# A change to a kernel

A Trainium2 kernel in raw Bass. Each change is traced through the code before it is run; then its result is given, and at the end why.

## The inputs

From the reference program:

~~~python
kernel_name = 'mk_early_fusion_d1_tok_img1024_r4_28f49a'
~~~

The reference program's inputs, by name, type and shape:

~~~text
x: float32 [8, 1024, 256, 4]
txt: float32 [8, 32, 256]
L0_tok_conv_w: float32 [1024, 4]
L0_tok_conv_b: float32 [1024]
L0_tok_read: float32 [4]
L0_attn_Wq: float32 [256, 256]
L0_attn_bq: float32 [256]
L0_attn_Wk: float32 [256, 256]
L0_attn_bk: float32 [256]
L0_attn_Wv: float32 [256, 256]
L0_attn_bv: float32 [256]
L0_attn_Wo: float32 [256, 256]
L0_attn_bo: float32 [256]
L0_attn_m: float32 [16]
L0_ffn_Wg: float32 [8, 256]
L0_ffn_W1: float32 [8, 256, 1024]
L0_ffn_b1: float32 [8, 1024]
L0_ffn_W2: float32 [8, 1024, 256]
L0_ffn_b2: float32 [8, 256]
~~~

## The kernel

This version passes the check below. Parts that the changes do not touch are left out, as marked.

~~~python
from contextlib import ExitStack
import concourse.bass as bass
from concourse import mybir
F32 = mybir.dt.float32
F32R = mybir.dt.float32r
BF16 = mybir.dt.bfloat16
I32 = mybir.dt.int32
U32 = mybir.dt.uint32
ALU = mybir.AluOpType
ACT = mybir.ActivationFunctionType
X = mybir.AxisListType.X
P = 128
B, TI, D, DV = 8, 1024, 256, 4
TX = 32
S = TI + TX
TOK = B * S
# ... lines 17 to 21 left out
E, H = 8, 1024
CAP = int(round(2 * TOK * 1.05 / E))
NT = TI // P
CT = 4
CW = CT * P
UNITS = NT // 2 + 1
SR = 111
ST = 20
SL = SR * ST
CC = 4
NCH = ST // CC
N2 = CC * SR
# ... lines 34 to 39 stand in the diff
        return value
# ... lines 41 to 49 stand in the diff
    def sb(name, shape, dt=F32):
        return ctx.enter_context(nc.sbuf_tensor(name, shape, dt))
    def sem(name):
        return ctx.enter_context(nc.semaphore(name))
    ones_bf = sb("ones_bf", [P, P], BF16)
    before_bf = sb("before_bf", [P, P], BF16)
    head_of = sb("head_of", [HEADS, D])
    value_of = sb("value_of", [DV, P])
    feat_of = sb("feat_of", [P, 32])
    block_mask = sb("block_mask", [P, P])
    rank = sb("rank", [P, NT + 1, E])
    valid = sb("valid", [P, 2 * E * (NT + 1)])
    no_reset = sb("no_reset", [P, 2 * E, NT + 2])
# ... lines 63 to 68 stand in the diff
    bqk_rows = sb("bqk_rows", [P, 2 * D])
    bo_rows = sb("bo_rows", [P, D])
    bv_rows = sb("bv_rows", [P, D])
    wg_in = sb("wg_in", [E, D])
    wgT = sb("wgT", [P, FB, 32])
    conv_in = sb("conv_in", [P, CBS, KC])
    conv_b_in = sb("conv_b_in", [CBS, P])
    read_in = sb("read_in", [DV, 1])
    m_in = sb("m_in", [HEADS, 1])
    read_col = sb("read_col", [P, 1])
    conv_col = sb("conv_col", [P, CBS, KC])
    conv_mat = sb("conv_mat", [P, CBS, KC, 32])
# ... lines 81 to 87 left out
    h_out = sb("h_out", [P, NT + 1, D])
# ... lines 89 to 104 left out
    eps = sb("eps", [P, 1])
    stats = sb("stats", [P, 2, NT + 1, 6])
    mean_var = sb("mean_var", [P, 2, NT + 1, 2])
# ... lines 108 to 122 left out
    place = sb("place", [P, 2 * E, NT + 1])
# ... lines 124 to 174 left out
    xf_ready = sem("xf_ready")
# ... lines 176 to 187 left out
    scattered = sem("scattered")
    out_stored = sem("out_stored")
# ... lines 190 to 192 left out
    def t_bank(dst, u):
        if dst is xfT:
            return ps_t[(u + 1) % 2]
        if dst is qT:
# ... lines 197 to 201 left out
    def loop(eng, body):
        body(0, True, False, 0)
        with eng.Fori(0, B - 1) as i:
            body(i + 1, True, True, i)
        body(B, False, True, B - 1)
    @block.sync
    def _(sp):
        normed_value, copied_value = sp.alloc_register("normed_value"), sp.alloc_register("copied_value")
        x4 = x.rearrange("b (c i p) d v -> (b c) p i (d v)", c=2, i=CT, p=P)
        def load_x(b, c, waits):
            if waits:
                sp.wait_ge(x_turned, 16 * (b - 1) + 8 * (c + 1))
            sp.dma_start(x_in[:, CT * c:CT * (c + 1), :],
                         x4[bass.ds(b * 2 + c, 1), :, :, :].rearrange("a p i n -> p (a i) n")
                         ).then_inc(x_loaded[c], 16)
        load_x(0, 0, False)
        for dst, src in (
            (wqk[:, :, 0:D], Wq.rearrange("(b p) n -> p b n", p=P)),
            (wqk[:, :, D:2 * D], Wk.rearrange("(b p) n -> p b n", p=P)),
            (wv[:], Wv.rearrange("(b p) n -> p b n", p=P)),
            (wo[:], Wo.rearrange("(b p) n -> p b n", p=P)),
            (bqk_rows[:, 0:D], bq.rearrange("(a n) -> a n", a=1).to_broadcast([P, D])),
            (bqk_rows[:, D:2 * D], bk.rearrange("(a n) -> a n", a=1).to_broadcast([P, D])),
            (bo_rows[:], bo.rearrange("(a n) -> a n", a=1).to_broadcast([P, D])),
            (bv_rows[:], bv.rearrange("(a n) -> a n", a=1).to_broadcast([P, D])),
            (wg_in[:], Wg),
            (conv_in[:], conv_w.rearrange("(b p) k -> p b k", p=P)),
            (conv_b_in[:], conv_b.rearrange("(b p) -> b p", p=P)),
            (read_in[:], read.rearrange("(v a) -> v a", a=1)),
            (m_in[:], m.rearrange("(v a) -> v a", a=1)),
        ):
            sp.dma_start(dst, src).then_inc(params_in, 16)
        sp.wait_ge(params_in, 16 * N_PARAM)
        def load_txt(b, waits):
            if waits:
                normed = in_register(sp, normed_value, UNITS * b)
                copied = in_register(sp, copied_value, 3 * b)
                sp.wait_ge(params_in, 16 * N_PARAM)
                sp.wait_ge(xln_ready, normed)
# ... lines 241 to 247 stand in the diff
                sp.dma_start(dst[bass.ds(b * S + c * CW, CW), :].rearrange("(i p) n -> p i n", p=P),
                             src[:, CT * c:CT * (c + 1), :]).then_inc(stored, 16)
            sp.wait_ge(ready, UNITS * b + UNITS)
            sp.dma_start(dst[bass.ds(b * S + TI, TX), :], src[0:TX, NT, :]).then_inc(stored, 16)
        load_x(0, 1, False)
        load_txt(0, False)
        for c in range(2):
            load_x(1, c, True)
        load_txt(1, True)
# ... lines 257 to 267 stand in the diff
                for (at, n, w), src in zip(W_AT, (W1, W2)):
                    sp.dma_start(x_in[:].rearrange("p i n -> p (i n)")[:, at:at + n * w].rearrange("p (b n) -> p b n", b=n),
                                 src[0:1, :, :].rearrange("a (b p) n -> p (a b) n", p=P)
                                 ).then_inc(keep["w1_loaded" if src is W1 else "w2_loaded"], 16)
        sp.wait_ge(out_stored, 16 * 3 * B)
        sp.wait_ge(xf_stored, 16 * 3 * B + 16)
    @block.gpsimd
    def _(pool):
        pool_value = pool.alloc_register("pool_value")
        n = [0]
        def step(ins, wait=True):
            n[0] += 1
            ins.then_inc(const_step, 1)
            if wait:
                pool.wait_ge(const_step, n[0])
        def keep_where(t, pattern, base, mult, op, fill=0.0):
            step(pool.affine_select(out=t, in_=t, compare_op=op, fill=fill, base=base, pattern=pattern,
# ... lines 285 to 291 stand in the diff
        step(pool.memset(xT[0][:, :, 0:KC - 1], 0.0))
        for t, v in ((head_of, 1.0), (value_of, 1.0)):
            step(pool.memset(t[:], v))
        keep_where(ident[:], [[-1, P]], 0, 1, ALU.not_equal, 1.0)
        keep_where(before_bf[:], [[1, P]], -1, -1, ALU.is_ge)
        keep_where(head_of[:], [[1, D]], 0, -HD, ALU.is_ge)
        keep_where(head_of[:], [[-1, D]], HD - 1, HD, ALU.is_ge)
        v3 = value_of[:].rearrange("v (a b) -> v a b", b=DV)
        keep_where(v3, [[0, P // DV], [-1, DV]], 0, 1, ALU.is_equal)
        keep_where(feat_of[:], [[-DV, 32]], 0, 1, ALU.is_ge)
        keep_where(feat_of[:], [[DV, 32]], DV - 1, -1, ALU.is_ge)
        step(pool.memset(valid[:].rearrange("p (k i) -> p k i", i=NT + 1)[TX:2 * TX, :, NT], 0.0))
        step(pool.memset(valid[:].rearrange("p (k i) -> p k i", i=NT + 1)[2 * TX:P, :, NT], 0.0))
        step(pool.memset(no_reset[:, :, 0:1], 0.0))
        step(pool.memset(bad_row[:, 1, :], float(CAP - 1)))
        step(pool.memset(bad_row[TX:2 * TX, :, NT:NT + 1], float(FAR)))
        step(pool.memset(bad_row[2 * TX:P, :, NT:NT + 1], float(FAR)))
        step(pool.memset(empty_slots[:, :, 0:1], float(FAR)))
        pool.memset(xf[:, 0, 0:1], 0.0).then_inc(xf_stored, 16)
        pool.iota(token_id[:], [[P, NT + 1]], base=0, channel_multiplier=1,
                  allow_small_or_imprecise_dtypes=True).then_inc(const_ready, 1)
# ... lines 313 to 318 stand in the diff
            if waits:
                pool.wait_ge(xf_ready, UNITS * b)
                pool.wait_ge(out_stored, 16 * 3 * b)
            for t0, t1 in ((0, CT), (CT, NT)):
                bc = bo_rows[:].rearrange("p (a n) -> p a n", a=1).to_broadcast([P, t1 - t0, D])
                pool.tensor_tensor(h_out[:, t0:t1, :], h[:, t0:t1, :], bc, ALU.add).then_inc(base_ready, 1)
            pool.tensor_tensor(h_out[0:TX, NT, :], h[0:TX, NT, :], bo_rows[0:TX, :], ALU.add
                               ).then_inc(base_ready, 1)
        def scatter(b):
            ready = in_register(pool, pool_value, b + 1)
            pool.wait_ge(const_ready, 1)
            pool.wait_ge(slots_ready, ready)
            for t in range(NT + 1):
                for k, tab in enumerate((tab_first, tab_second)):
                    pool.indirect_dma_start(
                        tab, bass.IndirectOffsetOnAxis(slot_i[:, k, t:t + 1].bitcast(U32), 0),
                        entry[:, k, t, :], None, bounds_check=E * SL - 1, oob_is_err=False,
                    ).then_inc(scattered, 16)
        def sum_k(b, tiles):
            for i in tiles:
# ... lines 339 to 345 left out
                    pool.tensor_copy(k_sum[:], k_n[:, 0, :]).then_inc(k_summed, 1)
                else:
                    pool.wait_ge(k_summed, (NT + 1) * b + i)
                    pool.tensor_tensor(k_sum[0:r, :], k_sum[0:r, :], k_n[0:r, i, :], ALU.add
                                       ).then_inc(k_summed, 1)
        def body(b, lag):
            sum_k(b - 1, range(CT, NT + 1))
            if lag:
                scatter(b - 2)
            residual(b, True)
            pool.wait_ge(kv_done, b)
            sum_k(b, range(CT))
# ... lines 358 to 371 stand in the diff
        act.activation(m_col[:], m_col[:], ACT.Exp, scale=-1.0).then_inc(setup_a, 1)
        act.wait_ge(setup_v, 5)
        act.activation(head_scale[:], head_scale[:], ACT.Exp, scale=-LOG_S).then_inc(setup_a, 1)
        def body(b, front, back, i):
            def root(n, c, measured, done, bb):
                tiles = slice(0, CT) if c == 0 else slice(CT, NT + 1)
                act.wait_ge(measured, 2 * bb + c + 1)
                act.activation(std[:, n, tiles], mean_var[:, n, tiles, 1], ACT.Sqrt, bias=eps[:, 0:1]).then_inc(done, 1)
            def x_blocks(*blocks):
                for g in blocks:
                    c = g // 8
# ... lines 383 to 392 left out
            def from_turned(dst, u, turned, ready, bb, per=UNITS):
                act.wait_ge(turned, per * bb + u + 1)
                if u < UNITS - 1:
                    act.copy(dst[:, :, 2 * u * P:(2 * u + 2) * P],
                             t_bank(dst, u)[:, 0:4 * P].rearrange("p (f t) -> p f t", f=FB)).then_inc(ready, 1)
                else:
                    act.copy(dst[:, :, NT * P:NT * P + TX],
                             t_bank(dst, u)[:, 0:2 * TX].rearrange("p (f t) -> p f t", f=FB)).then_inc(ready, 1)
# ... lines 401 to 492 left out
    def _(dve):
# ... lines 494 to 501 left out
        dve.tensor_scalar(m_col[:], m_col[:], 1.0, None, ALU.add).then_inc(setup_v, 1)
# ... lines 503 to 506 left out
        dve.tensor_scalar(conv_b_col[:], conv_b_col[:], read_col[:, 0:1], None, ALU.mult).then_inc(setup_v, 1)
        dve.tensor_scalar(conv_col[:], conv_in[:], read_col[:, 0:1], None, ALU.mult).then_inc(setup_v, 1)
# ... lines 509 to 511 left out
        dve.tensor_tensor(
# ... lines 513 to 515 left out
            ALU.mult).then_inc(setup_v, 1)
        dve.wait_ge(setup_mm, 4)
        dve.tensor_copy(h_bias[:], ps[1][:, 0:FB]).then_inc(setup_v, 1)
        dve.memset(place[:], 0.0).then_inc(counts_taken, 1)
        dve.wait_ge(setup_a, 2)
        def body(b, front, back, it):
# ... lines 522 to 532 left out
            def measure(n, c, src, done):
# ... lines 534 to 539 left out
                for t in tiles_of(c):
                    r = P if t < NT else TX
                    ins = dve.bn_aggr(mean_var[0:r, n, t, :], stats[0:r, n, t, :])
                ins.then_inc(done, 1)
            def center(n, c, bb, src, dst, std_done, ready):
# ... lines 545 to 549 left out
                for t in tiles:
                    r = P if t < NT else TX
                    ins = dve.tensor_scalar(dst[0:r, t, :], src[0:r, t, :], mean_var[0:r, n, t, 0:1],
                                            rstd[0:r, n, t:t + 1], ALU.subtract, ALU.mult)
# ... lines 554 to 565 left out
            def take_qk(t):
# ... lines 567 to 571 left out
                dve.tensor_tensor(qk[0:r, t % 3, :], bank[0:r, :], bqk_rows[0:r, :], ALU.add).then_inc(qk_taken, 1)
            def sum_squares(t):
                r = P if t < NT else TX
                dve.wait_ge(qk_squared, (NT + 1) * b + t + 1)
                dve.tensor_reduce(qk_ss[0:r, t % 3, :], qk_sq[0:r, t % 2, :].rearrange("p (h d) -> p h d", d=HD),
                                  X, ALU.add).then_inc(qk_summed, 1)
            def norm_qk(t):
# ... lines 579 to 586 left out
                for lo, dst in ((0, q_n), (1, k_n)):
# ... lines 588 to 590 left out
                    ins = dve.tensor_tensor(dst[0:r, t, :].rearrange("p (h d) -> p h d", d=HD),
                                            qk[0:r, t % 3, D * lo:D * lo + D].rearrange("p (h d) -> p h d", d=HD),
                                            inv.to_broadcast([r, HEADS, HD]), ALU.mult)
                ins.then_inc(qk_normed, 1)
            def out_rows(*pairs):
# ... lines 596 to 598 left out
                for u in pairs:
# ... lines 600 to 602 left out
                    dst = h_out[0:r, tiles, :].rearrange("p t n -> p (t n)")
                    dve.tensor_tensor(dst, ps_w[u % 2][0:r, 0:w], dst, ALU.add).then_inc(out_taken, 1)
            def measure_out(c):
                dve.wait_ge(out_taken, UNITS * (b - 1) + (2 if c == 0 else UNITS))
                measure(1, c, h_out, out_measured)
            def center_out(c):
                if c == 0:
                    dve.wait_ge(xf_stored, 16 * 3 * (b - 1) + 16)
                center(1, c, b - 1, h_out, xf, out_std, xf_ready)
            def kv_out():
                dve.wait_ge(kv_done, b)
                for f in range(FB):
                    ins = dve.scalar_tensor_tensor(out=kvT[:, f, :], in0=ps_w[0][:, f * P:(f + 1) * P],
                                                   scalar=head_scale[:, f:f + 1], in1=block_mask[:],
                                                   op0=ALU.mult, op1=ALU.mult)
                ins.then_inc(kv_ready, 1)
            W = NT + 1
            def wide(t):
                return t.rearrange("p (i a) -> p i a", a=1).to_broadcast([P, W, E])
# ... lines 622 to 631 left out
            def weights():
                dve.wait_ge(exp_done, b)
                v = step(dve.tensor_reduce(den[:], ex[:], X, ALU.add))
# ... lines 635 to 637 left out
                return step(dve.tensor_tensor(gate[:], ex[:], wide(top[:]), ALU.mult))
            def choose(k, v):
# ... lines 640 to 644 left out
                v = step(dve.tensor_tensor(same[:], same[:], rank[:], ALU.mult))
# ... lines 646 to 651 left out
                if k == 0:
                    return step(dve.scalar_tensor_tensor(out=gate[:], in0=hot[:, 0, :, :].rearrange("p e i -> p i e"),
                                                         scalar=-4.0, in1=gate[:], op0=ALU.mult, op1=ALU.add))
                dve.tensor_tensor(hot_bf[:], hot[:].rearrange("p k e i -> p (k e i)"), valid[:], ALU.mult
                                  ).then_inc(hot_ready, 1)
            def places():
                n = 2 * E * W
                dve.wait_ge(counts_done, b)
                v = step(dve.tensor_copy(runs[:, :, 1:], ps_c[:, n:2 * n].rearrange("p (k i) -> p k i", i=W)))
                then(v)
                v = step(dve.tensor_tensor_scan(ahead[:].rearrange("p k i -> p (k i)"),
                                                no_reset[:].rearrange("p k i -> p (k i)"),
                                                runs[:].rearrange("p k i -> p (k i)"), 0.0, ALU.mult, ALU.add))
                then(v)
                v = dve.tensor_tensor(place[:], ps_c[:, 0:n].rearrange("p (k i) -> p k i", i=W),
                                      ahead[:, :, 0:W], ALU.add)
                v.then_inc(counts_taken, 1)
            def slots():
                step(dve.tensor_copy(runs[:, :, 0:1], ahead[:, :, W:W + 1]))
                dve.wait_ge(counts_taken, b + 1)
                v = step(dve.tensor_tensor(place[:].rearrange("p k i -> p (k i)"), place[:].rearrange("p k i -> p (k i)"),
                                           hot_bf[:], ALU.mult))
                then(v)
                v = step(dve.tensor_reduce(count[:], place[:].rearrange("p (k e) i -> p k i e", k=2), X, ALU.add))
                then(v)
                v = step(dve.tensor_scalar(slot[:], count[:], float(CAP), float(FAR), ALU.is_ge, ALU.mult))
                then(v)
                v = step(dve.tensor_tensor(slot[:], slot[:], bad_row[:], ALU.add))
                v = step(dve.tensor_scalar(chosen_rank[:], chosen_rank[:], -float(SL), float(E * SL), ALU.mult, ALU.add))
# ... lines 681 to 687 stand in the diff
                    step(dve.tensor_copy(entry[:, k, :, 0], token_id[:]))
                v = step(dve.tensor_copy(entry[:, :, :, 1], best[:]))
                then(v)
                dve.tensor_scalar(token_id[:], token_id[:], float(S), None, ALU.add).then_inc(slots_ready, 1)
            if front:
                dve.wait_ge(xT_ready, 16 * b + 8)
                if back:
                    dve.wait_ge(conv_done, 4 * b)
                dve.tensor_copy(xT[1][:, :, 0:KC - 1], xT[0][:, :, CW:CW + KC - 1]).then_inc(halo_ready, 1)
            if back:
                kv_out()
            if front:
# ... lines 700 to 715 left out
            if back:
                out_rows(0, 1)
                measure_out(0)
                out_rows(2)
                center_out(0)
                out_rows(3, 4)
# ... lines 722 to 759 left out
        dve.wait_ge(slots_ready, B)
        dve.tensor_copy(taken[:], runs[:, 0:E, 0])
    @block.tensor
    def _(pe):
# ... lines 764 to 782 left out
        def body(b, front, back, it):
            W = NT + 1
# ... lines 785 to 794 left out
            def taps(c, f, between):
# ... lines 796 to 799 left out
                elif (c, f) == (0, 1):
                    if back:
                        pe.wait_ge(qk_taken, W * b)
                elif (c, f) == (1, 0):
                    pe.wait_ge(hT_ready, 4 * b + 1)
                    pe.wait_ge(halo_ready, b + 1)
                elif back:
# ... lines 807 to 816 left out
            def turn_pair(src, dst, u, turned, feature_rows=False):
                bank = t_bank(dst, u)
# ... lines 819 to 828 left out
            def turn_q(bb, u, free):
                for s, v in free:
                    pe.wait_ge(s, v)
                normed = W * bb + (2 * u + 2 if u < UNITS - 1 else W)
# ... lines 833 to 837 left out
            def add_A(bb, tiles, first, last):
                for t in tiles:
                    r = P if t < NT else TX
                    for f in range(FB):
                        ins = pe.matmul(ps_a[:, f * D:(f + 1) * D], xln[0:r, t, f * P:(f + 1) * P], k_n[0:r, t, :],
                                        start=(first and t == 0 and f == 0), stop=(last and t == NT),
# ... lines 844 to 857 left out
            def turn_xln(u):
                normed = UNITS * b + u + 1
                if u == UNITS - 1:
                    normed = in_register(pe, normed_value, normed)
                    copied = in_register(pe, pe_value, UNITS * b + 3)
# ... lines 863 to 866 left out
                else:
                    pe.wait_ge(xlnT_ready, copied)
                turn_pair(xln, xlnT, u, xln_turned)
            def qk_tile(t):
# ... lines 871 to 874 left out
                elif t == 1:
                    if back:
                        pe.wait_ge(M_ready, b)
                elif t < CT:
                    pe.wait_ge(qk_taken, W * b + t - 1)
                elif t == 4 or t == 5:
                    if back:
                        pe.wait_ge(out_taken, UNITS * b - 5 + t)
                    else:
                        pe.wait_ge(qk_taken, W * b + (4 if t == 4 else 3))
                else:
                    pe.wait_ge(qk_taken, W * b + t - 1)
# ... lines 887 to 890 left out
            def kv():
                pe.wait_ge(A_ready, b)
                pe.wait_ge(k_summed, W * b)
                pe.wait_ge(qk_taken, W * b - 1)
# ... lines 895 to 900 left out
            def fold():
# ... lines 902 to 904 left out
                else:
                    pe.wait_ge(qk_taken, W * b)
# ... lines 907 to 909 left out
            def attend(u):
# ... lines 911 to 914 left out
                if u < 2:
                    if front:
                        pe.wait_ge(qk_taken, W * b + 3 + u)
# ... lines 918 to 925 left out
            def turn_xf(u):
                bb = b - 1
                normed, copied = UNITS * bb + u + 1, UNITS * bb + u - 1
                if u == UNITS - 1:
                    normed = in_register(pe, normed_value, normed)
                    copied = in_register(pe, pe_value, copied)
                    pe.wait_ge(const_ready, 1)
                pe.wait_ge(xf_ready, normed)
# ... lines 934 to 936 left out
                else:
                    pe.wait_ge(xfT_ready, copied)
# ... lines 939 to 955 left out
            def counts():
                n = 2 * E * W
# ... lines 958 to 1015 left out
                if back:
                    turn_q(b, 0, [(xfT_ready, UNITS * b - 1)])
                    turn_q(b, 1, [(xfT_ready, UNITS * b)])
                    pe.wait_ge(A_ready, b)
                else:
                    turn_q(b, 0, [(xlnT_ready, UNITS * b + UNITS)])
                    turn_q(b, 1, [(xlnT_ready, UNITS * b + 4)])
                add_A(b, range(CT), True, False)
                qk_tile(8)
            if back:
                counts()
        loop(pe, body)
# ... lines 1028 to 1034 stand in the diff
        return ctx.enter_context(nc.sbuf_tensor(name, shape, dt))
    def sem(name):
        return ctx.enter_context(nc.semaphore(name))
    first = sb("first", [SR, E, ST, 2])
    second = sb("second", [SR, E, ST, 2])
# ... lines 1040 to 1045 stand in the diff
    w1_in, w2_in = (keep["x_in"][:].rearrange("p i n -> p (i n)")[:, at:at + n * w].rearrange("p (b n) -> p b n", b=n)
                    for at, n, w in W_AT)
    w1_hi, w1_lo = (sb(f"w1_{n}", [P, FB, H], F32R) for n in ("hi", "lo"))
    w2_hi, w2_lo = (sb(f"w2_{n}", [P, MB, D], F32R) for n in ("hi", "lo"))
    b1_col, b1_next = sb("b1_col", [P, MB]), sb("b1_next", [P, MB])
    b2_col = sb("b2_col", [P, FB])
    xg = sb("xg", [SR, CC, D])
    x_hi, x_lo = (sb(f"x_{n}", [P, FB, N2], F32R) for n in ("hi", "lo"))
    g = sb("g", [P, 4, N2])
# ... lines 1055 to 1060 stand in the diff
    t_step = sem("t_step")
    slots_no = sem("slots_no")
    plan_ready = sem("plan_ready")
    take_loaded = sem("take_loaded")
    give_loaded = sem("give_loaded")
    w1_loaded, w2_loaded = keep["w1_loaded"], keep["w2_loaded"]
    b1_loaded = sem("b1_loaded")
    b1_taken = sem("b1_taken")
    b2_loaded = sem("b2_loaded")
    w1_high = sem("w1_high")
    w2_high = sem("w2_high")
    w1_split = sem("w1_split")
    w2_split = sem("w2_split")
    gathered = sem("gathered")
    x_turned = sem("x_turned2")
    x_halves = sem("x_halves")
    x_split = sem("x_split")
    h_done = sem("h_done")
    gelu_done = sem("gelu_done")
    g_high = sem("g_high")
    g_split = sem("g_split")
    y_done = sem("y_done")
    yT_ready = sem("yT_ready")
# ... lines 1084 to 1090 stand in the diff
        def load_w1(e):
            sp.wait_ge(w1_split, MB * e)
            sp.dma_start(w1_in, W1[bass.ds(e, 1), :, :].rearrange("a (b p) n -> p (a b) n", p=P)
                         ).then_inc(w1_loaded, 16)
        def load_w2(e):
            sp.wait_ge(w2_split, MB * e)
            sp.dma_start(w2_in, W2[bass.ds(e, 1), :, :].rearrange("a (b p) n -> p (a b) n", p=P)
                         ).then_inc(w2_loaded, 16)
        def load_b1(e):
            sp.dma_start(b1_next[:], b1[bass.ds(e, 1), :].rearrange("a (m p) -> p (a m)", p=P),
                         allow_slow_non_contiguous=True).then_inc(b1_loaded, 16)
        def load_b2(e):
            sp.dma_start(b2_col[:], b2[bass.ds(e, 1), :].rearrange("a (m p) -> p (a m)", p=P),
                         allow_slow_non_contiguous=True).then_inc(b2_loaded, 16)
        def load_take(c):
            sp.dma_start(take[:], plan[:, bass.ds(c, 1), 0, :].rearrange("p a i -> p (a i)")
                         ).then_inc(take_loaded, 16)
        def load_give(c, first):
            if not first:
                sp.wait_ge(added, 64 * c)
            sp.dma_start(give[:], plan[:, bass.ds(c, 1), 1:3, :].rearrange("p a k i -> p (a k) i")
                         ).then_inc(give_loaded, 16)
        def expert(e, first=False, last=False):
            if not last:
                load_w1(e + 1)
                sp.wait_ge(b1_taken, e + 1)
                load_b1(e + 1)
            for j in range(NCH):
                c = NCH * e + j
                if not (last and j == NCH - 1):
                    sp.wait_ge(gathered, 64 * (c + 1))
                    load_take(c + 1)
                if j == 0:
# ... lines 1124 to 1130 stand in the diff
            sp.dma_start(dst[:].rearrange("p e i w -> p e (i w)"),
                         tab.rearrange("(e p i) w -> p e (i w)", e=E, p=SR)).then_inc(tables_in, 16)
        load_b1(0)
        sp.wait_ge(plan_ready, 1)
        load_take(0)
        expert(0, first=True)
# ... lines 1137 to 1147 stand in the diff
            pool.wait_ge(slots_no, 1)
            pool.wait_ge(take_loaded, loaded)
            for i in range(CC):
                pool.indirect_dma_start(xg[:, i, :], None, rows,
                                        bass.IndirectOffsetOnAxis(take[:, i:i + 1].bitcast(U32), 0)
                                        ).then_inc(gathered, 16)
        def add(c):
            loaded = in_register(pool, loaded_value, 16 * (c + 1))
            weighed = in_register(pool, weighed_value, 2 * (c + 1))
            before = in_register(pool, before_value, 64 * c)
            pool.wait_ge(slots_no, 1)
            pool.wait_ge(give_loaded, loaded)
            pool.wait_ge(y_ready, weighed)
# ... lines 1161 to 1182 stand in the diff
            for m in range(MB):
                act.wait_ge(h_done, MB * c + m + 1)
                if not (first and m < 4):
                    act.wait_ge(g_split, MB * c + m - 3)
                act.activation(g[:, m % 4, :], ps_h[m % 3][:, 0:N2], ACT.Gelu, bias=b1_col[:, m:m + 1]
                               ).then_inc(gelu_done, 1)
            act.wait_ge(y_done, c + 1)
            if not first:
                act.wait_ge(y_turned, 2 * c)
            for f in range(FB):
                ins = act.activation(yT[:, f, :], ps_y[f][:, 0:N2], ACT.Identity, bias=b2_col[:, f:f + 1])
            ins.then_inc(yT_ready, 1)
        body(0, True)
        with act.Fori(1, NG) as c:
# ... lines 1197 to 1203 stand in the diff
                          ALU.is_lt).then_inc(t_step, 1)
        dve.wait_ge(t_step, 1)
        dve.wait_ge(tables_in, 32)
        for w in range(2):
            dve.copy_predicated(second[:, :, :, w], is_first[:], first[:, :, :, w]).then_inc(t_step, 1)
        dve.wait_ge(t_step, 3)
# ... lines 1210 to 1216 stand in the diff
        def split_w1(e, m):
            cols = slice(m * P, (m + 1) * P)
            if m == 0:
                dve.wait_ge(w1_loaded, 16 * (e + 1))
            dve.tensor_copy(w1_hi[:, :, cols], w1_in[:, :, cols]).then_inc(w1_high, 1)
            dve.wait_ge(w1_high, MB * e + m + 1)
            dve.tensor_tensor(w1_lo[:, :, cols], w1_in[:, :, cols], w1_hi[:, :, cols].bitcast(F32), ALU.subtract
                              ).then_inc(w1_split, 1)
        def split_w2(e, m):
            if m == 0:
                dve.wait_ge(w2_loaded, 16 * (e + 1))
            dve.tensor_copy(w2_hi[:, m, :], w2_in[:, m, :]).then_inc(w2_high, 1)
            dve.wait_ge(w2_high, MB * e + m + 1)
            dve.tensor_tensor(w2_lo[:, m, :], w2_in[:, m, :], w2_hi[:, m, :].bitcast(F32), ALU.subtract
                              ).then_inc(w2_split, 1)
        def take_b1(e):
            dve.wait_ge(b1_loaded, 16 * (e + 1))
            dve.tensor_copy(b1_col[:], b1_next[:]).then_inc(b1_taken, 1)
        def split_x(c):
            for f in range(FB):
                dve.wait_ge(x_turned, 2 * c + f + 1)
                dve.tensor_copy(x_hi[:, f, :], ps_x[f][:, 0:N2]).then_inc(x_halves, 1)
            dve.wait_ge(x_halves, 2 * c + 2)
            for f in range(FB):
# ... lines 1241 to 1255 stand in the diff
                dve.wait_ge(y_done, c)
            for m in range(MB):
                if start:
                    split_w2(e, m)
                dve.wait_ge(gelu_done, MB * c + m + 1)
                dve.tensor_copy(g_hi[:, m, :], g[:, m % 4, :]).then_inc(g_high, 1)
                dve.wait_ge(g_high, MB * c + m + 1)
                dve.tensor_tensor(g_lo[:, m, :], g[:, m % 4, :], g_hi[:, m, :].bitcast(F32), ALU.subtract
                                  ).then_inc(g_split, 1)
                if m in (2, 5) and not first:
                    weigh(c - 1, m // 3)
                if end and not last:
                    dve.wait_ge(h_done, MB * c + m + 1)
                    split_w1(e + 1, m)
                if m == 5 and start:
                    dve.wait_ge(b2_loaded, 16 * (e + 1))
            if last:
                return
            dve.wait_ge(h_done, MB * (c + 1))
            if end:
                take_b1(e + 1)
            split_x(c + 1)
        def expert(e, first=False, last=False):
            chunk(NCH * e, e, start=True, first=first)
            if first:
                for j in range(1, NCH - 1):
                    chunk(NCH * e + j, e)
            else:
                with dve.Fori(1, NCH - 1) as j:
                    chunk(NCH * e + j, e)
            chunk(NCH * e + NCH - 1, e, end=True, last=last)
        for m in range(MB):
            split_w1(0, m)
        take_b1(0)
        split_x(0)
        expert(0, first=True)
        with dve.Fori(1, E - 1) as e:
            expert(e)
        expert(E - 1, last=True)
        weigh(NG - 1, 0)
        weigh(NG - 1, 1)
    @block.tensor
    def _(pe):
        def turn_x(c):
            pe.wait_ge(gathered, 64 * (c + 1))
            for f in range(FB):
                for i in range(CC):
                    ins = pe.transpose(ps_x[f][:, i * SR:(i + 1) * SR], xg[:, i, f * P:(f + 1) * P],
                                       ident[0:SR, 0:SR])
                ins.then_inc(x_turned, 1)
        def turn_y(c, half, first):
            if half == 0:
                pe.wait_ge(yT_ready, c + 1)
            if not (first and half == 0):
                pe.wait_ge(y_ready, 2 * c + half)
            for i in (0, 1):
                t = 2 * half + i
                for f in range(FB):
                    ins = pe.transpose(ps_r[0:SR, i * D + f * P:i * D + (f + 1) * P],
                                       yT[:, f, t * SR:(t + 1) * SR], ident[:])
            ins.then_inc(y_turned, 1)
        def product(dst, w_hi, w_lo, v_hi, v_lo, start, stop):
            pe.matmul(dst, w_hi, v_hi, start=start, stop=False)
            pe.matmul(dst, w_hi, v_lo, start=False, stop=False)
            return pe.matmul(dst, w_lo, v_hi, start=False, stop=stop)
        def body(c, first, last):
            pe.wait_ge(x_split, c + 1)
            for m in range(MB):
                if m >= 3:
                    pe.wait_ge(gelu_done, MB * c + m - 2)
                elif not first and m < 2:
                    pe.wait_ge(gelu_done, MB * c - 1 + m)
                cols = slice(m * P, (m + 1) * P)
                for f in range(FB):
                    ins = product(ps_h[m % 3][:, 0:N2], w1_hi[:, f, cols], w1_lo[:, f, cols],
                                  x_hi[:, f, :], x_lo[:, f, :], f == 0, f == FB - 1)
                ins.then_inc(h_done, 1)
                if not first and m in (2, 5):
                    turn_y(c - 1, m // 3, False)
            for k in range(MB):
                pe.wait_ge(g_split, MB * c + k + 1)
                for f in range(FB):
                    cols = slice(f * P, (f + 1) * P)
                    ins = product(ps_y[f][:, 0:N2], w2_hi[:, k, cols], w2_lo[:, k, cols],
                                  g_hi[:, k, :], g_lo[:, k, :], k == 0, k == MB - 1)
                if k == MB // 2 - 1 and not last:
                    turn_x(c + 1)
            ins.then_inc(y_done, 1)
        turn_x(0)
        body(0, True, False)
        with pe.Fori(1, NG - 1) as c:
            body(c, False, False)
        body(NG - 1, False, True)
        for half in (0, 1):
            turn_y(NG - 1, half, False)
# ... lines 1351 to 1359 stand in the diff
                "x_in": ctx.enter_context(nc.sbuf_tensor("x_in", [P, NT, CH], F32)),
                "w1_loaded": ctx.enter_context(nc.semaphore("w1_loaded")),
                "w2_loaded": ctx.enter_context(nc.semaphore("w2_loaded"))}
        with ExitStack() as one:
            stage_one(nc, one, dram, keep)
        with ExitStack() as two:
            stage_two(nc, two, dram, keep)
_INS = {'x': 'x', 'txt': 'txt', 'L0_tok_conv_w': 'conv_w', 'L0_tok_conv_b': 'conv_b', 'L0_tok_read': 'read',
        'L0_attn_Wq': 'Wq', 'L0_attn_bq': 'bq', 'L0_attn_Wk': 'Wk', 'L0_attn_bk': 'bk', 'L0_attn_Wv': 'Wv',
        'L0_attn_bv': 'bv', 'L0_attn_Wo': 'Wo', 'L0_attn_bo': 'bo', 'L0_attn_m': 'm', 'L0_ffn_Wg': 'Wg',
        'L0_ffn_W1': 'W1', 'L0_ffn_b1': 'b1', 'L0_ffn_W2': 'W2', 'L0_ffn_b2': 'b2'}
def kernel(**inputs):
# ... lines 1372 to 1376 left out
    arrays, dram = {}, {}
    for name, short in _INS.items():
        a = _np.ascontiguousarray(inputs[name])
        arrays[f"in_{name}_dram"] = a
        dram[short] = nc.dram_tensor(f"in_{name}_dram", a.shape, _mybir.dt.from_np(a.dtype), kind="ExternalInput").ap()
    dram["out"] = nc.dram_tensor("out_0_dram", (B, S, D), F32, kind="ExternalOutput").ap()
    tokens_attention_experts(nc, dram)
    r = _run(nc, [arrays], core_ids=[0])
    return r.results[0]["out_0_dram"]
~~~

## The check

Each version is built for the chip and then run in the instruction-level simulator with its race detector on. The run must end, and the outputs must be finite and agree with the reference within bounds. A version can fail by a data race, a semaphore race, a deadlock, NaN or inf, wrong values, a read of memory that it has not written, or a refusal by the build. The simulator fills memory that was never written with NaN and refuses most reads of bytes that still belong to an earlier tile.

## Change 1, to the kernel above

~~~diff
--- before.py
+++ after.py
@@ -34,6 +34,7 @@
 MB = H // P
 W_AT = ((0, FB, H), (FB * H, MB, D))
 FAR = 1 << 20
+EMPTYING = 2 + CC
 LN_EPS = 1e-5
 def in_register(eng, register, value):
     if isinstance(value, int):
@@ -41,9 +42,9 @@
     eng.reg_mov(register, value)
     return register
 def stage_one(nc, ctx, dram, keep):
-    x, txt, conv_w, conv_b, read, Wq, bq, Wk, bk, Wv, bv, Wo, bo, m, Wg, out = (
+    x, txt, conv_w, conv_b, read, Wq, bq, Wk, bk, Wv, bv, Wo, bo, m, Wg, sums = (
         dram[n] for n in ("x", "txt", "conv_w", "conv_b", "read", "Wq", "bq", "Wk", "bk", "Wv", "bv",
-                          "Wo", "bo", "m", "Wg", "out"))
+                          "Wo", "bo", "m", "Wg", "sums"))
     rows, tab_first, tab_second = dram["rows"], dram["tab_first"], dram["tab_second"]
     ident, taken, x_in = keep["ident"], keep["taken"], keep["x_in"]
     W1, W2 = dram["W1"], dram["W2"]
@@ -63,6 +64,7 @@
     bad_row = sb("bad_row", [P, 2, NT + 1])
     token_id = sb("token_id", [P, NT + 1])
     empty_slots = sb("empty_slots", [P, E * ST, 2])
+    zeros = sb("zeros", [P, D])
     wqk = sb("wqk", [P, FB, 2 * D])
     wv = sb("wv", [P, FB, D])
     wo = sb("wo", [P, FB, D])
@@ -241,7 +243,6 @@
                 sp.wait_ge(base_ready, copied)
             sp.dma_start(h[0:TX, NT, :], txt[bass.ds(b, 1), :, :].rearrange("a t n -> (a t) n")
                          ).then_inc(txt_loaded, 16)
-        o2 = out.rearrange("b s n -> (b s) n")
         def store(b, dst, src, ready, stored):
             for c in range(2):
                 sp.wait_ge(ready, UNITS * b + 2 * (c + 1))
@@ -257,11 +258,11 @@
         with sp.Fori(0, B - 2) as i:
             for c in range(2):
                 load_x(i + 2, c, True)
-            store(i, o2, h_out, xf_ready, out_stored)
+            store(i, sums, h_out, xf_ready, out_stored)
             store(i, rows, xf, xf_ready, xf_stored)
             load_txt(i + 2, True)
         for b in (B - 2, B - 1):
-            store(b, o2, h_out, xf_ready, out_stored)
+            store(b, sums, h_out, xf_ready, out_stored)
             store(b, rows, xf, xf_ready, xf_stored)
             if b == B - 2:
                 sp.wait_ge(x_turned, 16 * B)
@@ -285,7 +286,7 @@
                                     channel_multiplier=mult))
         for t, v in ((ident, 0.0), (ones_bf, 1.0), (before_bf, 1.0), (feat_of, 1.0), (valid, 1.0), (no_reset, 1.0), (bad_row, 0.0), (empty_slots, 0.0),
                      (lg, 0.0), (hot, 0.0), (runs, 0.0), (taken, 0.0), (k_sum, 0.0),
-                     (eps, LN_EPS), (mean_var, 1.0)):
+                     (eps, LN_EPS), (mean_var, 1.0), (zeros, 0.0)):
             step(pool.memset(t[:], v), wait=False)
         for e in range(E):
             step(pool.memset(rank[:, :, e:e + 1], float(E - e)), wait=False)
@@ -313,6 +314,8 @@
         for tab in (tab_first, tab_second):
             pool.dma_start(tab.rearrange("(p s) w -> p (s w)", p=SR),
                            empty_slots[0:SR, :, :].rearrange("p s w -> p (s w)")).then_inc(scattered, 16)
+        for i in range(CC):
+            pool.dma_start(sums[TOK + i * SR:TOK + (i + 1) * SR, :], zeros[0:SR, :]).then_inc(scattered, 16)
         def residual(b, waits):
             pool.wait_ge(h_ready, 4 * b + 4)
             pool.wait_ge(txt_loaded, 16 * b + 16)
@@ -358,14 +361,14 @@
         pool.wait_ge(params_in, 16 * N_PARAM)
         residual(0, False)
         sum_k(0, range(CT))
-        pool.wait_ge(scattered, 32)
+        pool.wait_ge(scattered, 16 * EMPTYING)
         body(1, False)
         with pool.Fori(0, B - 2) as i:
             body(i + 2, True)
         sum_k(B - 1, range(CT, NT + 1))
         scatter(B - 2)
         scatter(B - 1)
-        pool.wait_ge(scattered, 16 * 2 * (NT + 1) * B + 32)
+        pool.wait_ge(scattered, 16 * (2 * (NT + 1) * B + EMPTYING))
     @block.scalar
     def _(act):
         act.wait_ge(setup_v, 3)
@@ -681,7 +684,7 @@
                 then(v)
                 v = step(dve.tensor_tensor(slot[:], slot[:], chosen_rank[:], ALU.add))
                 then(v)
-                dve.wait_ge(scattered, 16 * 2 * W * (b - 1) + 32)
+                dve.wait_ge(scattered, 16 * (2 * W * (b - 1) + EMPTYING))
                 v = step(dve.tensor_tensor(slot_i[:, 0, :], slot[:, 0, :], count[:, 0, :], ALU.add))
                 v = step(dve.tensor_tensor(slot_i[:, 1, :], slot[:, 1, :], count[:, 1, :], ALU.subtract))
                 for k in range(2):
@@ -1028,7 +1031,7 @@
 LOG_S = 6.962243464266207
 V_FRONT, V_BOTH, V_BACK = 29, 70, 41
 def stage_two(nc, ctx, dram, keep):
-    W1, b1, W2, b2, out = (dram[n] for n in ("W1", "b1", "W2", "b2", "out"))
+    W1, b1, W2, b2, sums = (dram[n] for n in ("W1", "b1", "W2", "b2", "sums"))
     rows, tab_first, tab_second = dram["rows"], dram["tab_first"], dram["tab_second"]
     ident, taken = keep["ident"], keep["taken"]
     def sb(name, shape, dt=F32):
@@ -1040,6 +1043,7 @@
     slot_no = sb("slot_no", [SR, ST])
     is_first = sb("is_first", [SR, E, ST], I32)
     near = sb("near", [SR, E * ST])
+    spare = sb("spare", [SR, E * NCH, CC])
     plan = sb("plan", [SR, E * NCH, 3, CC], I32)
     take = sb("take", [SR, CC], I32)
     give = sb("give", [SR, 2, CC], I32)
@@ -1055,6 +1059,7 @@
     g_hi, g_lo = (sb(f"g_{n}", [P, MB, N2], F32R) for n in ("hi", "lo"))
     yT = sb("yT", [P, FB, N2])
     y = sb("y", [SR, CC, D])
+    y_last = sb("y_last", [SR, NCH, CC, D])
     ps = [ctx.enter_context(nc.psum_tensor(f"qs{i}", [P, 512], F32)) for i in range(8)]
     ps_h, ps_y, ps_x, ps_r = ps[0:3], ps[3:5], ps[5:7], ps[7]
     tables_in = sem("tables_in")
@@ -1084,7 +1089,11 @@
     y_turned = sem("y_turned")
     y_ready = sem("y_ready")
     added = sem("added")
+    based = sem("based")
+    copied = sem("copied")
+    placed = sem("placed")
     NG = E * NCH
+    LAST = NG - NCH
     block = ctx.enter_context(nc.Block())
     @block.sync
     def _(sp):
@@ -1124,7 +1133,12 @@
                     if not first:
                         sp.wait_ge(yT_ready, c)
                     load_b2(e)
-                load_give(c, first and j == 0)
+                if not last:
+                    load_give(c, first and j == 0)
+                elif j == 0:
+                    sp.wait_ge(added, 64 * LAST)
+                    for b in range(B):
+                        sp.dma_start(dram["out"][b, :, :], sums[b * S:(b + 1) * S, :]).then_inc(copied, 16)
                 if j == 1 and not last:
                     load_w2(e + 1)
         for tab, dst in ((tab_first, first), (tab_second, second)):
@@ -1137,11 +1151,14 @@
         with sp.Fori(1, E - 1) as e:
             expert(e)
         expert(E - 1, last=True)
+        sp.wait_ge(copied, 16 * B)
     @block.gpsimd
     def _(pool):
         loaded_value, weighed_value, before_value = (
             pool.alloc_register(f"{n}_value") for n in ("loaded", "weighed", "before"))
         pool.iota(slot_no[:], [[1, ST]], base=0, channel_multiplier=ST,
+                  allow_small_or_imprecise_dtypes=True).then_inc(slots_no, 1)
+        pool.iota(spare[:], [[0, E * NCH], [SR, CC]], base=TOK, channel_multiplier=1,
                   allow_small_or_imprecise_dtypes=True).then_inc(slots_no, 1)
         def gather(c):
             loaded = in_register(pool, loaded_value, 16 * (c + 1))
@@ -1161,22 +1178,39 @@
             if not (isinstance(c, int) and c == 0):
                 pool.wait_ge(added, before)
             for i in range(CC):
-                pool.indirect_dma_start(dram["out_rows"], bass.IndirectOffsetOnAxis(give[:, 0, i:i + 1].bitcast(U32), 0),
-                                        y[:, i, :], None, bounds_check=TOK - 1, oob_is_err=False,
-                                        compute_op=ALU.add).then_inc(added, 16)
-        gather(0)
+                pool.indirect_dma_start(sums, bass.IndirectOffsetOnAxis(give[:, 0, i:i + 1].bitcast(U32), 0),
+                                        y[:, i, :], None, compute_op=ALU.add).then_inc(added, 16)
+        def gather_sums(j):
+            for i in range(CC):
+                pool.indirect_dma_start(y_last[:, j, i, :], None, sums,
+                                        bass.IndirectOffsetOnAxis(plan[:, LAST + j, 0, i:i + 1].bitcast(U32), 0)
+                                        ).then_inc(based, 16)
+        def place(j):
+            pool.wait_ge(y_ready, 2 * (LAST + j + 1))
+            for i in range(CC):
+                pool.indirect_dma_start(dram["out_rows"],
+                                        bass.IndirectOffsetOnAxis(plan[:, LAST + j, 1, i:i + 1].bitcast(U32), 0),
+                                        y_last[:, j, i, :], None, bounds_check=TOK - 1, oob_is_err=False
+                                        ).then_inc(placed, 16)
         def gather_next(c):
             pool.wait_ge(x_turned, 2 * (c + 1))
             gather(c + 1)
         gather_next(0)
         gather_next(1)
         add(0)
-        with pool.Fori(2, NG - 1) as c:
+        with pool.Fori(2, LAST + 1) as c:
             gather_next(c)
             add(c - 1)
-        add(NG - 2)
-        add(NG - 1)
-        pool.wait_ge(added, 64 * NG)
+        pool.wait_ge(added, 64 * LAST)
+        gather_sums(0)
+        for j in range(1, NCH):
+            if j < NCH - 1:
+                gather_next(LAST + j)
+            gather_sums(j)
+        pool.wait_ge(copied, 16 * B)
+        for j in range(NCH):
+            place(j)
+        pool.wait_ge(placed, 64 * NCH)
     @block.scalar
     def _(act):
         def body(c, first):
@@ -1197,7 +1231,7 @@
             body(c, False)
     @block.vector
     def _(dve):
-        dve.wait_ge(slots_no, 1)
+        dve.wait_ge(slots_no, 2)
         dve.tensor_tensor(is_first[:],
                           slot_no[:].rearrange("p (a i) -> p a i", a=1).to_broadcast([SR, E, ST]),
                           taken[0:SR, :].rearrange("p (e a) -> p e a", a=1).to_broadcast([SR, E, ST]),
@@ -1210,7 +1244,7 @@
         dve.tensor_scalar(near[:], second[:, :, :, 0].rearrange("p e i -> p (e i)"), float(TOK - 1), None, ALU.min
                           ).then_inc(t_step, 1)
         chunks = second[:].rearrange("p e (c q) w -> p (e c) q w", q=CC)
-        dve.tensor_copy(plan[:, :, 1, :], chunks[:, :, :, 0]).then_inc(t_step, 1)
+        dve.tensor_tensor(plan[:, :, 1, :], chunks[:, :, :, 0], spare[:], ALU.min).then_inc(t_step, 1)
         dve.tensor_copy(plan[:, :, 2, :].bitcast(F32), chunks[:, :, :, 1]).then_inc(t_step, 1)
         dve.wait_ge(t_step, 6)
         dve.tensor_copy(plan[:, :, 0, :], near[:].rearrange("p (c q) -> p c q", q=CC)).then_inc(plan_ready, 1)
@@ -1241,15 +1275,23 @@
                 ins = dve.tensor_tensor(x_lo[:, f, :], ps_x[f][:, 0:N2], x_hi[:, f, :].bitcast(F32), ALU.subtract)
             ins.then_inc(x_split, 1)
         def weigh(c, half):
+            last = isinstance(c, int) and c >= LAST
             dve.wait_ge(y_turned, 2 * c + half + 1)
-            if half == 0:
+            if last:
+                dve.wait_ge(based, 64 * (c - LAST + 1))
+            elif half == 0:
                 dve.wait_ge(give_loaded, 16 * (c + 1))
                 if not (isinstance(c, int) and c == 0):
                     dve.wait_ge(added, 64 * c)
             for i in (0, 1):
                 t = 2 * half + i
-                ins = dve.tensor_scalar(y[:, t, :], ps_r[0:SR, i * D:(i + 1) * D], give[:, 1, t:t + 1].bitcast(F32),
-                                        None, ALU.mult)
+                rows_in = ps_r[0:SR, i * D:(i + 1) * D]
+                if last:
+                    dst = y_last[:, c - LAST, t, :]
+                    ins = dve.scalar_tensor_tensor(out=dst, in0=rows_in, scalar=plan[:, c, 2, t:t + 1].bitcast(F32),
+                                                   in1=dst, op0=ALU.mult, op1=ALU.add)
+                else:
+                    ins = dve.tensor_scalar(y[:, t, :], rows_in, give[:, 1, t:t + 1].bitcast(F32), None, ALU.mult)
             ins.then_inc(y_ready, 1)
         def chunk(c, e, start=False, end=False, first=False, last=False):
             if not first:
@@ -1351,9 +1393,10 @@
 def tokens_attention_experts(nc, dram):
     with ExitStack() as ctx:
         rows = nc.dram_tensor("rows", [TOK, D], F32).ap()
+        sums = nc.dram_tensor("sums", [TOK + N2, D], F32).ap()
         tab_first = nc.dram_tensor("tab_first", [E * SL, 2], F32).ap()
         tab_second = nc.dram_tensor("tab_second", [E * SL, 2], F32).ap()
-        dram = dict(dram, rows=rows, tab_first=tab_first, tab_second=tab_second,
+        dram = dict(dram, rows=rows, sums=sums, tab_first=tab_first, tab_second=tab_second,
                     out_rows=dram["out"].rearrange("b s n -> (b s) n"))
         keep = {"ident": ctx.enter_context(nc.sbuf_tensor("ident", [P, P], F32)),
                 "taken": ctx.enter_context(nc.sbuf_tensor("taken", [P, E], F32)),
~~~

### Trace

1. The diff, in order.
- `EMPTYING = 2 + CC` is 6.
- Stage one takes `sums` in place of `out` and allocates `zeros` [P, D].
- `store` writes `h_out` to `sums`; the local `o2` goes.
- `zeros` joins the memset list. Four DMAs write zeros to `sums` rows TOK onward, each adding 16 to `scattered`.
- The `scattered` waits move from a base of 32 to a base of 96, in pool and in DVE.
- Stage two adds `spare`, `y_last`, the semaphores `based`, `copied`, `placed`, and `LAST`.
- SP skips `load_give` for the last expert and instead copies `sums` to `out`, eight DMAs, then waits for `copied`.
- Pool adds an iota into `spare`. `add` targets `sums` without a bounds check, `gather_sums` and `place` are new, the line `gather(0)` is removed, and the loop bound and the tail change.
- DVE waits `slots_no` 2, clamps plan row 1 with `spare`, and `weigh` gains a last-expert branch.
- The host code allocates `sums` with TOK + N2 rows.

2. Stage one zeroing. Pool memsets `zeros` with `wait=False` inside the same list as `empty_slots`, and later `step` calls wait on `const_step` up to n, which counts every memset. So `zeros` is complete before the DMAs. Its rows are TOK + i·111 to TOK + (i+1)·111, i = 0..3, ending at TOK + 444 = TOK + N2. The stores cover rows below TOK, since b·S + TI + TX is at most 8·1056 = TOK. They are disjoint.

3. The `scattered` counts. Six DMAs give 96 = 16·6. Each `scatter` gives 2·9·16 = 288. DVE for b = 1 waits 96; for b = 8 it waits 288·7 + 96. Pool's end waits 288·8 + 96. Every scatter issues after pool's wait for 96, so the early count cannot be mixed. This closes.

4. Can an index leave `sums`? Empty slots hold `FAR` = 1048576. `spare[p, c, q]` = TOK + 111q + p, at most TOK + 3·111 + 110 = TOK + 443. A real token is below TOK, so `min` keeps it. All indices are within TOK + 444 rows and distinct inside one DMA, which the Trainium skill (DMA: Bandwidth & Descriptors) demands for an indirect accumulate. The two iotas raise `slots_no` to 2, and DVE waits 2 before reading `spare`. Pool's own `slots_no` wait of 1 guards nothing new that it reads. Closed.

5. Operands and space. `scalar_tensor_tensor` has one PSUM input, one SBUF input and a [P,1] SBUF scalar; both SBUF operands start at partition 0. `plan` holds fp32 bits in row 2, and `bitcast(F32)` restores them. `y_last` is 5·4·256·4 = 20480 bytes per partition. The large stage-two buffers (x_in 32768, w1 and w2 halves 32768, xg 4096, x halves 7104, g 7104, g halves 28416, yT 3552, y 4096) plus `y_last` come to 140384 bytes, far below about 208 KiB. Stage one grows by 1024 bytes for `zeros`; its total cannot be formed. Nothing printed points to a refusal.

6. Pool's sequence in stage two, run from the start. After the iotas and definitions, the first executed call is `gather_next(0)`:
`pool.wait_ge(x_turned, 2 * (c + 1))` with c = 0, so it needs `x_turned` of 2, and then `gather(1)`. The former first call `gather(0)` stood among the removed lines. Is it put back further on? The added lines after it are `def gather_sums`, `def place`, the changed `Fori`, and the tail; none calls `gather(0)`. `gather` is otherwise called only by `gather_next`, as `gather(c + 1)`, whose smallest index is 1.

7. Who raises `x_turned` in stage two? It is `sem("x_turned2")`, a name separate from stage one's. Its only increment is in `turn_x`, `ins.then_inc(x_turned, 1)`, twice per call. PE begins with `turn_x(0)`, whose first line is `pe.wait_ge(gathered, 64 * (c + 1))`, so it needs 64.

8. Who raises `gathered`? Only `gather`, four DMAs of 16. `gather_sums` raises `based`; `place` raises `placed`. So `gathered` stays 0 until pool passes `x_turned >= 2`, and `x_turned` stays 0 until PE passes `gathered >= 64`. The cycle is closed between pool and PE.

9. Could another engine break it? SP issues `load_take(0)`, then in `expert(0)`, at j = 0, waits `gathered` 64, so it stops too. DVE in `split_x(0)` waits `x_turned` 1. ACT waits `h_done`. No other engine increments either semaphore.

10. The remaining code, briefly. The loop `Fori(2, 36)` adds chunks 1 to 34; with `add(0)` that is 35 adds, matching 64·LAST. The gathers of `gather_next` cover 1 to 36 and then 37 to 39 from j = 1..3, so only index 0 is missing, confirming step 6. For the tail, `place` follows `copied` of 128 and `y_ready` of 2(LAST+j+1), so the write to `out` comes after the copy. `gather_sums` and the copy both only read `sums` after `added` reaches 64·LAST. `weigh` waits `based` 64(c−LAST+1) before the in-place add; pool issues the next `gather_sums` on a shared semaphore, where chunk 1's early increments could help meet chunk 0's count. The Trainium skill (the same DMA page) warns that a shared semaphore can pass early in this way. The `x_turned` wait before the next issue does not cover it, but this place is never reached.

11. Weighing. Stage one shows no new fault, so the run should arrive at stage two. There pool waits for a transpose that needs chunk 0's gather, which no instruction issues any more. This holds on every schedule and comes before any access to `y_last` or the `based` doubt. The forecast is a hang at the very start of stage two.

Verdict before the run: it deadlocks (chance of passing: 2 in 100).

### Result

The version deadlocked.

~~~text
DeadlockException: Deadlock detected!
simulate(): machine quiescent with 56 timeline(s) still parked — deadlock:
  core 0 I-2676: parked on SemWait { wait: SyncWait { sync_type: semaphore, id: 173, ant_name: Some("gathered"), wait_mode: sem_ge_imm, wait_value: Some(64), wait_reg: None }, receive_overhead_ns: 0 }
  core 0 I-2860: parked on SemWait { wait: SyncWait { sync_type: semaphore, id: 174, ant_name: Some("x_turned2"), wait_mode: sem_ge_imm, wait_value: Some(2), wait_reg: None }, receive_overhead_ns: 8 }
  core 0 I-3137: parked on SemWait { wait: SyncWait { sync_type: semaphore, id: 177, ant_name: Some("h_done"), wait_mode: sem_ge_imm, wait_value: Some(1), wait_reg: None }, receive_overhead_ns: 8 }
  core 0 I-3264: parked on SemWait { wait: SyncWait { sync_type: semaphore, id: 174, ant_name: Some("x_turned2"), wait_mode: sem_ge_imm, wait_value: Some(1), wait_reg: None }, receive_overhead_ns: 7 }
[cut]
~~~

## Trying a fix

Steps 6 to 8 found it: pool is parked on `x_turned2` at 2 and PE on `gathered` at 64, because the change removed `gather(0)`. The patch restores it, and also mends two later waits: the `based` race doubted in step 10, and DVE's register loop, which skips `weigh`'s last branch.

~~~diff
--- before.py
+++ after.py
@@ -1196,4 +1196,5 @@
             pool.wait_ge(x_turned, 2 * (c + 1))
             gather(c + 1)
+        gather(0)
         gather_next(0)
         gather_next(1)
@@ -1207,4 +1208,5 @@
             if j < NCH - 1:
                 gather_next(LAST + j)
+            pool.wait_ge(based, 64 * j)
             gather_sums(j)
         pool.wait_ge(copied, 16 * B)
@@ -1320,5 +1322,5 @@
         def expert(e, first=False, last=False):
             chunk(NCH * e, e, start=True, first=first)
-            if first:
+            if first or last:
                 for j in range(1, NCH - 1):
                     chunk(NCH * e + j, e)
~~~

`gather(0)` gives PE its first 64. In the last expert, a register `c` sends `weigh(35)` to `give_loaded` 576, while SP loads only 35 gives, 560; plain integers take the `based` branch. Waiting 64j orders each `gather_sums` after the counted increments, and those need nothing from DVE, so no cycle forms. The unrolled loop adds instructions but no bytes. What remains is the indirect traffic on `sums` and `out_rows`, which this run reaches for the first time. Chance of passing: 85 in 100.

The patched version passed the check.

The pass confirms that the restored call, the `based` wait and the unrolled loop together suffice; the patched version was not run on a chip. The patch cures the deadlock and keeps the change. It gives up the overlap of one `gather_sums` with the next, and the last expert's rolled DVE loop. No run tested the `based` or the loop hunk alone, so neither is proven by itself.

## Why change 1 failed

The rule comes from the code: when each of two engines waits for a count that only the other can raise after its own wait, some increment must come without passing either wait: one of the two engines issues it before its own wait, or a third engine supplies it. The deleted first call, which stood ahead of pool's wait, had supplied it.

A second rule, worked out from the code and not shown by a run of its own: a Python test such as `isinstance(c, int)` is decided while the kernel is built, so a chunk number from a register loop takes the ordinary branch. Before the change `weigh` treated the last expert like the others, and SP loaded every give, so the rolled loop did no harm.

A chip would hang too on the first fault, since the waits are the kernel's own; the Trainium skill's page on debugging hangs lists unsatisfiable semaphore waits as a cause.

The trace in hindsight. The forecast was right, by the right cause. Steps 6 to 8 decided it, and the message confirms step 9's waits. One false statement, step 10: "`weigh` waits `based` 64(c−LAST+1) before the in-place add". In the failing version that holds for chunks 38 and 39 alone. For 35, 36 and 37 the last expert's `dve.Fori(1, NCH - 1)` makes `c` symbolic, and the ordinary branch waits for gives that SP no longer loads.

Step 10's doubt about the shared `based` is sound in kind, but in the failing version no wait takes chunk 0's count of 64. The fault lies at chunk 38's wait for 256: `gather_sums(4)` is ordered neither after that wait nor after the increments that it counts. The patched version orders each later `gather_sums` after the earlier increments with `pool.wait_ge(based, 64 * j)`. The first deadlock came before that place, so no run shows the race itself.

To carry over. When a change rewrites a pipelined gather loop, check that the priming call before the first wait still exists, and count by index which chunks are gathered. Where a branch tests `isinstance(c, int)`, check that every chunk meant for it is passed as a plain Python integer, from an unrolled loop or a direct call. Where several batches share one semaphore and a wait counts only some of them, check that each later batch is ordered after the counted increments or after the wait that counts them.
